# A change to a kernel

A Trainium2 kernel in raw Bass. Each change is traced through the code before it is run; then its result is given, and at the end why.

## The inputs

From the reference program:

~~~python
kernel_name = 'mk_dlrm_tower_d1_rec_r8_7f6306'
~~~

The reference program's inputs, by name, type and shape:

~~~text
r_dense_features: float32 [512, 128]
ids: int32 [512, 26]
tbl_0: float32 [125000, 128]
tbl_1: float32 [1000, 128]
tbl_2: float32 [12500, 128]
tbl_3: float32 [12500, 128]
tbl_4: float32 [12500, 128]
tbl_5: float32 [1250, 128]
tbl_6: float32 [1000, 128]
tbl_7: float32 [12500, 128]
tbl_8: float32 [12500, 128]
tbl_9: float32 [1250, 128]
tbl_10: float32 [12500, 128]
tbl_11: float32 [12500, 128]
tbl_12: float32 [1250, 128]
tbl_13: float32 [12500, 128]
tbl_14: float32 [1000, 128]
tbl_15: float32 [1250, 128]
tbl_16: float32 [1250, 128]
tbl_17: float32 [1250, 128]
tbl_18: float32 [1000, 128]
tbl_19: float32 [1000, 128]
tbl_20: float32 [1000, 128]
tbl_21: float32 [1000, 128]
tbl_22: float32 [1000, 128]
tbl_23: float32 [1250, 128]
tbl_24: float32 [1250, 128]
tbl_25: float32 [1250, 128]
W_top1: float32 [607, 512]
b_top1: float32 [512]
W_top2: float32 [512, 256]
b_top2: float32 [256]
W_top3: float32 [256, 1]
~~~

## The kernel

This version passes the check below.

~~~python
from contextlib import ExitStack
import concourse.bass as bass
from concourse import mybir
F32 = mybir.dt.float32
I32 = mybir.dt.int32
U32 = mybir.dt.uint32
F32R = mybir.dt.float32r
ALU = mybir.AluOpType
ACT = mybir.ActivationFunctionType
P = 128
B = 512
D = 128
F = 26
N = F + 1
TILES = B // P
H1, H2 = 512, 256
QUAD = 32
QUADS = P // QUAD
BLOCKS = P // QUADS
CHUNKS = 4
REPEAT = 5
ROWS = N + REPEAT
UNDER = [(0, 11, 5, ROWS), (1, 2, 1, ROWS), (2, 6, 1, ROWS), (3, 22, 1, ROWS)]
OVER = [(0, 1, 5, 7), (1, 12, 1, 15), (2, 17, 1, 21), (3, 7, 1, 10)]
TABLE_ROWS = [125000, 1000, 12500, 12500, 12500, 1250, 1000, 12500, 12500, 1250, 12500, 12500, 1250,
              12500, 1000, 1250, 1250, 1250, 1000, 1000, 1000, 1000, 1000, 1250, 1250, 1250]
LOOKED_UP = 10
TP = 125
SPREAD = 112
by_size = sorted(range(F), key=lambda f: TABLE_ROWS[f])
LOOKUPS = by_size[:LOOKED_UP]
GATHERED = by_size[LOOKED_UP:]
LAST = LOOKED_UP - 1
HALVED = LOOKED_UP - 2
DENSE_SLOT = REPEAT
GATHERED_SLOTS = list(range(DENSE_SLOT + 1, DENSE_SLOT + 1 + len(GATHERED)))
LOOKED_UP_SLOTS = [n for n in range(N) if n != DENSE_SLOT and n not in GATHERED_SLOTS]
SLOT_TABLE = [None] * N
for n, f in list(zip(GATHERED_SLOTS, GATHERED)) + list(zip(LOOKED_UP_SLOTS, LOOKUPS)):
    SLOT_TABLE[n] = f
NBLK = [TABLE_ROWS[f] // TP for f in LOOKUPS]
MAX_BLOCKS = max(NBLK)
SIZES = sorted(set(NBLK))
RAW = 3
PARTS = 2
HOT = 22
PER_COMPARE = 4
FIRST_COMPARE = 2
SUMS = 2
IDS = 3
FIRST_HOT = [sum(NBLK[:j]) for j in range(LOOKED_UP)]
BY_SCALAR = [2 if j < LAST else 3 for j in range(LOOKED_UP)]
BY_VECTOR = [n - m for n, m in zip(NBLK, BY_SCALAR)]
assert all(TABLE_ROWS[f] % TP == 0 for f in LOOKUPS)
PER_GROUP = 4
GROUPS = [GATHERED_SLOTS[a:a + PER_GROUP] for a in range(0, len(GATHERED), PER_GROUP)]
NG = len(GROUPS)
TURNS = [(t, g) for t in range(TILES) for g in range(NG)]
def runs(slots):
    out = []
    for i, n in enumerate(slots):
        if i and n == slots[i - 1] + 1:
            out[-1][2] = n + 1
        else:
            out.append([i, n, n + 1])
    return out
QUARTERS = H1 // P
WIDE = 2 * QUAD
BANKS = 4
RUN = BLOCKS // BANKS
PAIRS = P // 2
KEEP = 2
AHEAD = 3
WEIGHTS_FROM = 6
W1_PIECES = 2 + CHUNKS
W2_PIECES = QUARTERS // 2
TURN_AFTER = [1, 2, 3, 4, 5, 6, 7]
LOOK_TURNS = []
for j in range(HALVED):
    LOOK_TURNS += [("look", j)] + [("turn", n) for n, after in enumerate(TURN_AFTER) if after == j]
    if j == 0:
        LOOK_TURNS += [("dense", 0)]
ONE_BANK = 12
VECTOR_TURNS = [1, 7, 8, 9, 10, 12, 14]
TENSOR_STEPS = LOOK_TURNS + [
    ("look half", 0), ("turn", 7), ("products", 0), ("look half", 1), ("turn", 8), ("turn", 9), ("products", 1),
    ("turn", 10), ("most of layer1", 0), ("turn", 11), ("rest of layer1", 0), ("products", 2), ("turn", 12),
    ("layer2", 0), ("turn", 13), ("layer1", 1), ("turn", 14), ("most of layer1", 2), ("turn", 15),
    ("rest of layer1", 2), ("products", 3), ("layer3", 0), ("layer2", 1), ("layer2", 2), ("last layer1", 3),
    ("layer3", 1), ("layer2", 3), ("layer3", 2), ("layer3", 3),
]
VECTOR_STEPS = [
    ("turn", 7), ("products", 0), ("turn", 8), ("turn", 9), ("weights", 0), ("products", 1), ("turn", 10),
    ("turn", 12), ("products", 2), ("turn", 14), ("products", 3), ("layer2", 3), ("layer3", 0), ("layer3", 1),
    ("layer3", 2), ("layer3", 3),
]
SCALAR_STEPS = [
    ("products", 0), ("look half", 1), ("products", 1), ("turn", 11), ("layer1", 0), ("products", 2), ("turn", 13),
    ("layer2", 0), ("layer1", 1), ("turn", 15), ("layer1", 2), ("products", 3), ("layer2", 1), ("layer2", 2),
    ("layer1", 3), ("layer2", 3),
]
def product_rows():
    held = {}
    for k, m, step, rows in UNDER + OVER:
        for c in range(CHUNKS):
            for n in range(rows):
                held[c, QUAD * k + n] = (n if n < N else n - N, m + c * step)
    where, seen = {}, set()
    for at, (n, m) in sorted(held.items()):
        if n != m and (min(n, m), max(n, m)) not in seen:
            seen.add((min(n, m), max(n, m)))
            where[at] = (n, m)
    assert len(seen) == N * (N - 1) // 2
    return where
def dlrm_tower(nc, dense, idx_rows, ids_look, tables, w1, w2, small, out):
    with ExitStack() as ctx:
        def sb(name, shape, dt=F32):
            return ctx.enter_context(nc.sbuf_tensor(name, shape, dt))
        def psum(name, shape):
            return ctx.enter_context(nc.psum_tensor(name, shape, F32))
        def sem(name):
            return ctx.enter_context(nc.semaphore(name))
        idx = sb("idx", [P, TILES, F], I32)
        dense_rows = sb("dense_rows", [P, TILES, D])
        vecs = sb("vecs", [P, KEEP, NG, PER_GROUP, D])
        vecs_t = sb("vecs_t", [P, TILES, PAIRS, ROWS, 2])
        dense_t = sb("dense_t", [P, TILES, P])
        ident = sb("ident", [P, P])
        w1_sb = sb("w1_sb", [P, 2 + CHUNKS, H1])
        w2_sb = sb("w2_sb", [P, H1 // P, H2])
        small_sb = sb("small_sb", [P, 8])
        b1_col, b2_col, w3_col = small_sb[:, 0:4], small_sb[:, 4:6], small_sb[:, 6:8]
        shared = sb("shared", [P, 2, 2, B])
        prods = shared[:, 0].rearrange("p t (c r) -> p t c r", r=P)
        h1 = shared[:, 1].rearrange("p t (c r) -> p t c r", r=P)
        third = sb("third", [P, 2, B])
        def distance(j, i):
            return shared[0:TP, j % 2, i, :] if i < 2 else third[0:TP, j % 2, :]
        h2 = sb("h2", [P, TILES, H2 // P, P])
        ids_rows = sb("ids_rows", [LOOKED_UP, B], I32)
        ids_rows_f = sb("ids_rows_f", [LOOKED_UP, B], F32R)
        pick = sb("pick", [LOOKED_UP, LOOKED_UP, P], F32R)
        row_of = sb("row_of", [P, len(SIZES), MAX_BLOCKS])
        table = sb("table", [P, RAW, MAX_BLOCKS, D])
        table_hi = sb("table_hi", [P, PARTS, MAX_BLOCKS, D], F32R)
        table_lo = sb("table_lo", [P, PARTS, MAX_BLOCKS, D], F32R)
        one_hot = sb("one_hot", [P, HOT, B], F32R)
        one = sb("one", [P, 1])
        warm = sb("warm", [P, 1])
        y_sb = table[0:1, 0, 0:TILES, :].rearrange("p t d -> p (t d)")
        bank = psum("bank", [P, 2 * BANKS, 512])
        turned = [bank[:, 2 + i, :].rearrange("p (s r) -> p s r", r=P) for i in range(2)]
        gram_cols = bank[:, BANKS:, 0:2 * N * RUN].rearrange("p k (m b) -> p k m b", b=RUN)
        looked_up = [bank[:, j % SUMS, :] for j in range(LOOKED_UP)]
        ids_ps = [bank[:, BANKS + i, :] for i in range(IDS)]
        first_ids_for_act = bank[:, BANKS + IDS, :]
        h1_banks = [bank[:, i, :].rearrange("p (o r) -> p o r", r=P) for i in (1, BANKS + 2, BANKS + 3, 0)]
        def h1_ps(t, o):
            return h1_banks[o][:, 0, :] if t == TILES - 1 else h1_banks[0 if t % 2 else 3][:, o, :]
        def h2_ps(t, o):
            if t == TILES - 1 and o == 1:
                return bank[:, BANKS, 0:P]
            return turned[1][:, o + 2 if t == 2 else o, :]
        y_ps = bank[0:1, 2, :].rearrange("o (t r) -> o t r", r=P)
        last_y_ps = bank[0:1, BANKS + 1, 0:P]
        idx_in = sem("idx_in")
        dense_in = sem("dense_in")
        w_in = sem("w_in")
        row_in = sem("row_in")
        pick_ok = sem("pick_ok")
        row_f_ok = sem("row_f_ok")
        ids_ps_ok = sem("ids_ps_ok")
        dense_ok = sem("dense_ok")
        dense_out = sem("dense_out")
        half_ok = sem("half_ok")
        table_in = [sem(f"table_in{i}") for i in range(RAW)]
        rows_ok = sem("rows_ok")
        hi_ok = sem("hi_ok")
        lo_ok = sem("lo_ok")
        one_ok = sem("one_ok")
        hot_dve = sem("hot_dve")
        hot_act = sem("hot_act")
        distance_ok = sem("distance_ok")
        hot_used = sem("hot_used")
        look_out = sem("look_out")
        gathered = [[sem(f"gathered{t}_{g}") for g in range(NG)] for t in range(TILES)]
        ident_zero = sem("ident_zero")
        ident_ok = sem("ident_ok")
        w_dense_ok = sem("w_dense_ok")
        turned_ok = sem("turned_ok")
        slots_act = sem("slots_act")
        slots_dve = sem("slots_dve")
        gram_ok = sem("gram_ok")
        half_gram_ok = sem("half_gram_ok")
        prods_dve = sem("prods_dve")
        prods_act = sem("prods_act")
        h1_ok = sem("h1_ok")
        h1_out = sem("h1_out")
        h2_ok = sem("h2_ok")
        h2_out = sem("h2_out")
        h2_dve = sem("h2_dve")
        y_ok = sem("y_ok")
        y_out = sem("y_out")
        stored = sem("stored")
        BY_ENGINE = (QUADS // 2) * (len(UNDER) + len(OVER))
        EARLY = (QUADS // 2) * len(UNDER)
        def looked(j):
            return FIRST_HOT[j] + NBLK[j]
        def pieces(n):
            return len(runs(GROUPS[n % NG]))
        def bank_of_turn(n):
            return n % 2 if n < ONE_BANK else 0
        def outs(by_vector, n):
            return sum(pieces(i) for i in range(n + 1) if (i in VECTOR_TURNS) == by_vector)
        def turn_is_out(engine, n):
            if n in VECTOR_TURNS:
                engine.wait_ge(slots_dve, outs(True, n))
            else:
                engine.wait_ge(slots_act, outs(False, n))
        def tile_is_out(engine, t):
            n = NG * (t + 1) - 1
            engine.wait_ge(slots_dve, outs(True, n))
            engine.wait_ge(slots_act, outs(False, n))
            engine.wait_ge(dense_out, 2)
        def load_table(engine, j):
            f = LOOKUPS[j]
            rows = tables[f].rearrange("(p c) d -> p c d", p=TP)
            if j >= RAW:
                engine.wait_ge(lo_ok, j - RAW + 1)
            for a, b in [(0, SPREAD), (SPREAD, TP)]:
                engine.dma_start(table[a:b, j % RAW, 0:NBLK[j], :], rows[a:b]).then_inc(table_in[j % RAW], 16)
        def copy_slots(engine, copy, done, n):
            t, g = TURNS[n]
            engine.wait_ge(turned_ok, n + 1)
            slots = GROUPS[g]
            src = turned[bank_of_turn(n)].rearrange("d s (r x) -> d s r x", x=2)
            for i, a, b in runs(slots):
                copy(vecs_t[:, t, :, a:b, :].rearrange("d r s x -> d s r x"), src[:, i:i + b - a]).then_inc(done, 1)
        def move_products(copy, t, q, part, banks):
            k, m, step, rows = part
            g, x = q // 2, q % 2
            m += x * N
            at = WIDE * x + QUAD * g
            src = gram_cols[QUAD * q:QUAD * q + rows, banks, m:m + (CHUNKS - 1) * step + 1:step, :]
            dst = prods[QUAD * k:QUAD * k + rows, t % 2, :, at + RUN * banks.start:at + RUN * banks.stop]
            return copy(dst.rearrange("p c (k b) -> p c k b", b=RUN), src.rearrange("p k c b -> p c k b"))
        def copy_products(engine, copy, done, t, quads):
            whole = slice(0, BANKS)
            first = BY_ENGINE * t
            if t >= 2:
                engine.wait_ge(h1_ok, QUARTERS * (t - 1))
            if t == TILES - 1:
                engine.wait_ge(half_gram_ok, 1)
                for q in quads:
                    for part in UNDER:
                        move_products(copy, t, q, part, slice(0, BANKS // 2)).then_inc(done, 1)
                first += EARLY
                whole = slice(BANKS // 2, BANKS)
            engine.wait_ge(gram_ok, t + 1)
            for q in quads:
                for part in UNDER:
                    move_products(copy, t, q, part, whole).then_inc(done, 1)
            for i, q in enumerate(quads):
                for n, part in enumerate(OVER):
                    engine.wait_ge(done, first + len(UNDER) * i + n + 1)
                    move_products(copy, t, q, part, slice(0, BANKS)).then_inc(done, 1)
        def copied(t):
            return BY_ENGINE * (t + 1) + (EARLY if t == TILES - 1 else 0)
        block = ctx.enter_context(nc.Block())
        @block.sync
        def _(sp):
            sp.dma_start(idx[:], idx_rows).then_inc(idx_in, 16)
            load_table(sp, 0)
            load_table(sp, 1)
            sp.dma_start(dense_rows[:], dense).then_inc(dense_in, 16)
            load_table(sp, 2)
            for j in range(3, LOOKED_UP):
                load_table(sp, j)
            sp.dma_start(small_sb[:], small).then_inc(w_in, 16)
            for i in range(W1_PIECES + W2_PIECES):
                if i % 2 == 0:
                    t, g = TURNS[WEIGHTS_FROM + i // 2]
                    sp.wait_ge(gathered[t][g], 16 * PER_GROUP)
                if i < W1_PIECES:
                    sp.dma_start(w1_sb[:, i, :], w1[:, i, :]).then_inc(w_in, 16)
                else:
                    c = 2 * (i - W1_PIECES)
                    sp.dma_start(w2_sb[:, c:c + 2, :], w2[:, c:c + 2, :]).then_inc(w_in, 16)
            sp.wait_ge(y_out, TILES)
            sp.dma_start(out.rearrange("b o -> o b"), y_sb).then_inc(stored, 16)
            sp.wait_ge(stored, 16)
        @block.gpsimd
        def _(pool):
            def gather(t, g):
                n = NG * t + g
                if n > AHEAD:
                    pool.wait_ge(turned_ok, n - AHEAD)
                for i, s in enumerate(GROUPS[g]):
                    f = SLOT_TABLE[s]
                    nc.gpsimd.indirect_dma_start(
                        out=vecs[:, t % KEEP, g, i, :], out_offset=None, in_=tables[f],
                        in_offset=bass.IndirectOffsetOnAxis(
                            ap=idx[:, t, f:f + 1].bitcast(U32), axis=0),
                    ).then_inc(gathered[t][g], 16)
            nc.gpsimd.memset(ident[:], 0.0).then_inc(ident_zero, 1)
            pool.wait_ge(ident_zero, 1)
            nc.gpsimd.affine_select(out=ident[:], in_=ident[:], compare_op=ALU.not_equal, fill=1.0, base=0,
                                    pattern=[[-1, P]], channel_multiplier=1).then_inc(ident_ok, 1)
            for i, nb in enumerate(SIZES):
                nc.gpsimd.iota(row_of[:, i, 0:nb], pattern=[[1, nb]], base=0, channel_multiplier=nb,
                               allow_small_or_imprecise_dtypes=True).then_inc(rows_ok, 1)
            pool.wait_ge(idx_in, 16)
            for t, g in TURNS:
                gather(t, g)
        @block.tensor
        def _(pe):
            def pairs_copied(t):
                pe.wait_ge(prods_dve, copied(t))
                pe.wait_ge(prods_act, copied(t))
            def quarter1_dense(t, o):
                nc.tensor.matmul(h1_ps(t, o), w1_sb[:, 0, o * P:(o + 1) * P], dense_t[:, t, :], start=True, stop=False)
            def quarter1_pairs(t, o):
                for c in range(CHUNKS):
                    mm = nc.tensor.matmul(h1_ps(t, o), w1_sb[:, 2 + c, o * P:(o + 1) * P], prods[:, t % 2, c, :],
                                          start=False, stop=(c == CHUNKS - 1))
                mm.then_inc(h1_ok, 1)
            def mlp1(t, quarters):
                for o in quarters:
                    if o == 0:
                        pairs_copied(t)
                        if t == 0:
                            pe.wait_ge(w_in, 16 * (1 + W1_PIECES + W2_PIECES))
                            pe.wait_ge(w_dense_ok, 1)
                            pe.wait_ge(look_out, LOOKED_UP + SUMS)
                        else:
                            pe.wait_ge(h1_out, QUARTERS * (t - 1))
                    quarter1_dense(t, o)
                    quarter1_pairs(t, o)
            def mlp1_last():
                t = TILES - 1
                pe.wait_ge(h1_out, QUARTERS * (t - 1))
                quarter1_dense(t, 0)
                pairs_copied(t)
                quarter1_pairs(t, 0)
                for o in range(1, QUARTERS):
                    if o == QUARTERS - 1:
                        pe.wait_ge(h1_out, QUARTERS * t)
                    quarter1_dense(t, o)
                    quarter1_pairs(t, o)
            def mlp2(t):
                if t == 0:
                    turn_is_out(pe, ONE_BANK - 1)
                elif t != 2:
                    pe.wait_ge(h2_out, 2 * t)
                order = [(c, o) for c in range(QUARTERS) for o in range(2)] if t == TILES - 1 else \
                    [(c, o) for o in range(2) for c in range(QUARTERS)]
                for c, o in order:
                    if o == 0:
                        pe.wait_ge(h1_out, QUARTERS * t + c + 1)
                    mm = nc.tensor.matmul(h2_ps(t, o), w2_sb[:, c, o * P:(o + 1) * P], h1[:, t % 2, c, :],
                                          start=(c == 0), stop=(c == QUARTERS - 1))
                    if c == QUARTERS - 1:
                        mm.then_inc(h2_ok, 1)
            def mlp3(t):
                if t == 0:
                    turn_is_out(pe, len(TURNS) - 1)
                if t == TILES - 1:
                    pe.wait_ge(h2_dve, 1)
                    pe.wait_ge(h2_out, 2 * t + 1)
                else:
                    pe.wait_ge(h2_out, 2 * t + 2)
                to = last_y_ps if t == TILES - 1 else y_ps[:, t, :]
                for c in range(H2 // P):
                    mm = nc.tensor.matmul(to, w3_col[:, c:c + 1], h2[:, t, c, :], start=(c == 0),
                                          stop=(c == H2 // P - 1))
                mm.then_inc(y_ok, 1)
            def turn_dense():
                pe.wait_ge(ident_ok, 1)
                pe.wait_ge(dense_in, 16)
                for t in range(TILES):
                    mm = nc.tensor.transpose(turned[1][:, t, :], dense_rows[:, t, :], ident[:])
                mm.then_inc(dense_ok, 1)
            def turn(n):
                t, g = TURNS[n]
                pe.wait_ge(gathered[t][g], 16 * PER_GROUP)
                if n == 1:
                    pe.wait_ge(dense_out, 2)
                if n >= 2:
                    turn_is_out(pe, n - 1 if n > ONE_BANK else n - 2)
                for i in range(PER_GROUP):
                    mm = nc.tensor.transpose(turned[bank_of_turn(n)][:, i, :], vecs[:, t % KEEP, g, i, :], ident[:])
                mm.then_inc(turned_ok, 1)
            def spread_ids(j, to):
                nc.tensor.matmul(to, pick[:, j, :], ids_rows_f[:], start=True, stop=True).then_inc(ids_ps_ok, 1)
            def spread_first_ids():
                pe.wait_ge(pick_ok, 1)
                pe.wait_ge(row_f_ok, 1)
                spread_ids(0, ids_ps[0])
                spread_ids(0, first_ids_for_act)
                spread_ids(1, ids_ps[1])
            def spread_next_ids(j):
                if j == 0:
                    spread_ids(2, ids_ps[2])
                if j + IDS < LOOKED_UP:
                    pe.wait_ge(hot_dve, sum(BY_VECTOR[:j + 1]))
                    pe.wait_ge(distance_ok, sum(BY_SCALAR[:j + 1]))
                    spread_ids(j + IDS, ids_ps[j % IDS])
            def look_up(j):
                if j >= SUMS:
                    pe.wait_ge(look_out, j - SUMS + 1)
                pe.wait_ge(hi_ok, j + 1)
                for c in range(NBLK[j]):
                    k = FIRST_HOT[j] + c
                    if c < BY_VECTOR[j]:
                        pe.wait_ge(hot_dve, sum(BY_VECTOR[:j]) + c + 1)
                    else:
                        pe.wait_ge(hot_act, sum(BY_SCALAR[:j]) + c - BY_VECTOR[j] + 1)
                    nc.tensor.matmul(looked_up[j], table_hi[0:TP, j % PARTS, c, :], one_hot[0:TP, k % HOT, :],
                                     start=(c == 0), stop=False)
                spread_next_ids(j)
                pe.wait_ge(lo_ok, j + 1)
                for c in range(NBLK[j]):
                    k = FIRST_HOT[j] + c
                    nc.tensor.matmul(looked_up[j], table_lo[0:TP, j % PARTS, c, :], one_hot[0:TP, k % HOT, :],
                                     start=False, stop=(c == NBLK[j] - 1)).then_inc(hot_used, 1)
            def look_up_half(j, h):
                samples = slice(B // 2 * h, B // 2 * (h + 1))
                sums = looked_up[j][:, 0:B // 2]
                pe.wait_ge(look_out, j - SUMS + 1 + h * SUMS)
                if h == 0:
                    pe.wait_ge(hi_ok, j + 1)
                    if j == LAST:
                        pe.wait_ge(lo_ok, j + 1)
                parts = [(c, part) for c in range(NBLK[j]) for part in range(2)] if j == LAST else \
                    [(c, part) for part in range(2) for c in range(NBLK[j])]
                for n, (c, part) in enumerate(parts):
                    k = FIRST_HOT[j] + c
                    if h == 0 and part == 0 and c < BY_VECTOR[j]:
                        pe.wait_ge(hot_dve, sum(BY_VECTOR[:j]) + c + 1)
                    elif h == 0 and part == 0:
                        pe.wait_ge(hot_act, sum(BY_SCALAR[:j]) + c - BY_VECTOR[j] + 1)
                    elif h == 0 and c == 0:
                        pe.wait_ge(lo_ok, j + 1)
                    table_part = (table_hi, table_lo)[part]
                    mm = nc.tensor.matmul(sums, table_part[0:TP, j % PARTS, c, :], one_hot[0:TP, k % HOT, samples],
                                          start=(n == 0), stop=(n == len(parts) - 1))
                mm.then_inc(half_ok, 1)
            def products(t):
                tile_is_out(pe, t)
                pe.wait_ge(look_out, LOOKED_UP + SUMS * (t // 2))
                if t >= 1:
                    pe.wait_ge(prods_dve, BY_ENGINE * t)
                    pe.wait_ge(prods_act, BY_ENGINE * t)
                for b in range(BLOCKS):
                    for g in range(P // WIDE):
                        first = BLOCKS * g + b // 2 * 2
                        both = vecs_t[:, t, first:first + 2, :, b % 2]
                        mm = nc.tensor.matmul(gram_cols[WIDE * g:WIDE * (g + 1), b // RUN, :, b % RUN],
                                              both.rearrange("p x s -> p (x s)"), both[:, :, 0:N],
                                              start=True, stop=True)
                    if t == TILES - 1 and b == BLOCKS // 2 - 1:
                        mm.then_inc(half_gram_ok, 1)
                mm.then_inc(gram_ok, 1)
            spread_first_ids()
            for step, i in TENSOR_STEPS:
                if step == "turn":
                    turn(i)
                elif step == "dense":
                    turn_dense()
                elif step == "look":
                    look_up(i)
                elif step == "look half":
                    for j in range(HALVED, LOOKED_UP):
                        look_up_half(j, i)
                elif step == "products":
                    products(i)
                elif step == "layer1":
                    mlp1(i, range(QUARTERS))
                elif step == "most of layer1":
                    mlp1(i, range(QUARTERS - 1))
                elif step == "rest of layer1":
                    mlp1(i, range(QUARTERS - 1, QUARTERS))
                elif step == "last layer1":
                    mlp1_last()
                elif step == "layer2":
                    mlp2(i)
                else:
                    mlp3(i)
        @block.vector
        def _(dve):
            def copy_y(t):
                dve.wait_ge(y_ok, TILES if t == TILES - 1 else TILES - 1)
                y = y_sb[:, t * P:(t + 1) * P].rearrange("o (b x y) -> o x b y", x=2, y=2)
                y_from = last_y_ps if t == TILES - 1 else y_ps[:, t, :]
                nc.vector.tensor_copy(y, y_from.rearrange("o (x b y) -> o x b y", x=2, y=2)).then_inc(y_out, 1)
            def last_relu2():
                t, o = TILES - 1, 1
                dve.wait_ge(h2_ok, 2 * t + o + 1)
                nc.vector.tensor_scalar(h2[:, t, o, :], h2_ps(t, o), b2_col[:, o:o + 1], 0.0, ALU.add, ALU.max)\
                    .then_inc(h2_dve, 1)
            def make_one_hot(j):
                dve.wait_ge(ids_ps_ok, j + 2 if j else 1)
                if j:
                    dve.wait_ge(distance_ok, sum(BY_SCALAR[:j + 1]))
                c = 0
                while c < BY_VECTOR[j]:
                    k = FIRST_HOT[j] + c
                    n = min(PER_COMPARE if j else FIRST_COMPARE, BY_VECTOR[j] - c, HOT - k % HOT)
                    if k + n > HOT:
                        dve.wait_ge(hot_used, k + n - HOT)
                    ids = ids_ps[j % IDS][0:TP, :].unsqueeze(1)
                    rows = row_of[0:TP, SIZES.index(NBLK[j]), c:c + n].unsqueeze(2)
                    nc.vector.tensor_tensor(one_hot[0:TP, k % HOT:k % HOT + n, :], ids.to_broadcast([TP, n, B]),
                                            rows.to_broadcast([TP, n, B]), ALU.is_equal).then_inc(hot_dve, n)
                    c += n
                    if j == LAST and c == PER_COMPARE:
                        split_table(j)
            def split_table(j):
                dve.wait_ge(hi_ok, j + 1)
                if j >= PARTS:
                    dve.wait_ge(hot_used, looked(j - PARTS))
                nc.vector.tensor_tensor(table_lo[0:TP, j % PARTS, 0:NBLK[j], :], table[0:TP, j % RAW, 0:NBLK[j], :],
                                        table_hi[0:TP, j % PARTS, 0:NBLK[j], :].bitcast(F32),
                                        ALU.subtract).then_inc(lo_ok, 1)
            nc.vector.memset(one[:], 1.0).then_inc(one_ok, 1)
            dve.wait_ge(ident_ok, 1)
            nc.vector.tensor_copy(pick[:], ident[0:LOOKED_UP, 0:LOOKED_UP].unsqueeze(2).to_broadcast(
                [LOOKED_UP, LOOKED_UP, P])).then_inc(pick_ok, 1)
            dve.wait_ge(rows_ok, len(SIZES))
            for j in range(LOOKED_UP):
                make_one_hot(j)
                for n, after in enumerate(TURN_AFTER):
                    if after == j - 2 and n in VECTOR_TURNS:
                        copy_slots(dve, nc.vector.tensor_copy, slots_dve, n)
                if j < LAST:
                    split_table(j)
            for step, i in VECTOR_STEPS:
                if step == "turn":
                    copy_slots(dve, nc.vector.tensor_copy, slots_dve, i)
                elif step == "products":
                    copy_products(dve, nc.vector.tensor_copy, prods_dve, i, [0, 1])
                elif step == "weights":
                    dve.wait_ge(w_in, 16 * (1 + W1_PIECES + W2_PIECES))
                    nc.vector.tensor_tensor(w1_sb[:, 0, :], w1_sb[:, 0, :], w1_sb[:, 1, :], ALU.add)\
                        .then_inc(w_dense_ok, 1)
                elif step == "layer2":
                    last_relu2()
                else:
                    copy_y(i)
        @block.scalar
        def _(act):
            def relu1(t):
                if t == 0:
                    act.wait_ge(w_in, 16 * (1 + W1_PIECES + W2_PIECES))
                if t >= 2:
                    act.wait_ge(h2_ok, 2 * (t - 1))
                if t < TILES - 1:
                    act.wait_ge(h1_ok, QUARTERS * (t + 1))
                for o in range(QUARTERS):
                    if t == TILES - 1:
                        act.wait_ge(h1_ok, QUARTERS * t + o + 1)
                    nc.scalar.activation(h1[:, t % 2, o, :], h1_ps(t, o), ACT.Relu,
                                         bias=b1_col[:, o:o + 1]).then_inc(h1_out, 1)
            def relu2(t):
                halves = 1 if t == TILES - 1 else 2
                act.wait_ge(h2_ok, 6 if t == 1 else 2 * t + halves)
                for o in range(halves):
                    nc.scalar.activation(h2[:, t, o, :], h2_ps(t, o), ACT.Relu,
                                         bias=b2_col[:, o:o + 1]).then_inc(h2_out, 1)
            def table_hi_part(j):
                act.wait_ge(table_in[j % RAW], 32 * (j // RAW + 1))
                if j >= PARTS:
                    act.wait_ge(hot_used, looked(j - PARTS))
                nc.scalar.copy(table_hi[0:TP, j % PARTS, 0:NBLK[j], :], table[0:TP, j % RAW, 0:NBLK[j], :])\
                    .then_inc(hi_ok, 1)
            def move_sums(j, tiles, sums):
                s = LOOKED_UP_SLOTS[j]
                again = s + N if s < REPEAT else s
                slots = vecs_t[:, tiles, :, s:again + 1:N, :].rearrange("p t r s x -> p s (t r) x")
                sums = sums.rearrange("p (s r x) -> p s r x", s=1, x=2)
                nc.scalar.copy(slots, sums.to_broadcast(slots.shape)).then_inc(look_out, 1)
            def slots_of_lookup(j):
                act.wait_ge(hot_used, looked(j))
                move_sums(j, slice(0, TILES), looked_up[j])
            def slots_of_half(j, h):
                act.wait_ge(half_ok, SUMS * h + j - HALVED + 1)
                move_sums(j, slice(TILES // 2 * h, TILES // 2 * (h + 1)), looked_up[j][:, 0:B // 2])
            def copy_dense():
                act.wait_ge(dense_ok, 1)
                slot = vecs_t[:, :, :, DENSE_SLOT:DENSE_SLOT + 1, :].rearrange("p t r s x -> p s (t r) x")
                nc.scalar.copy(slot, turned[1].rearrange("p t (r s x) -> p s (t r) x", s=1, x=2)).then_inc(dense_out, 1)
                nc.scalar.copy(dense_t[:].rearrange("d t (x b y) -> d t x b y", x=2, y=2),
                               turned[1].rearrange("d t (b x y) -> d t x b y", x=2, y=2)).then_inc(dense_out, 1)
            def make_distances(j):
                if j == 0:
                    act.wait_ge(rows_ok, len(SIZES))
                act.wait_ge(ids_ps_ok, j + 2)
                ids = ids_ps[j % IDS] if j else first_ids_for_act
                for i in range(BY_SCALAR[j]):
                    c = BY_VECTOR[j] + i
                    if j >= 2 and i < BY_SCALAR[j - 2]:
                        act.wait_ge(hot_act, sum(BY_SCALAR[:j - 2]) + i + 1)
                    at = row_of[0:TP, SIZES.index(NBLK[j]), c:c + 1]
                    nc.scalar.activation(distance(j, i), ids[0:TP, :], ACT.Square, bias=at,
                                         scale=-1.0).then_inc(distance_ok, 1)
            def make_one_hot_blocks(j):
                for i in range(BY_SCALAR[j]):
                    k = FIRST_HOT[j] + BY_VECTOR[j] + i
                    act.wait_ge(distance_ok, sum(BY_SCALAR[:j]) + i + 1)
                    if k >= HOT:
                        act.wait_ge(hot_used, k - HOT + 1)
                    nc.scalar.activation(one_hot[0:TP, k % HOT, :], distance(j, i), ACT.Relu,
                                         bias=one[0:TP], scale=-1.0).then_inc(hot_act, 1)
            act.dma_start(ids_rows[:], ids_look).then_inc(row_in, 16)
            act.wait_ge(one_ok, 1)
            nc.scalar.activation(warm[:], one[:], ACT.Relu)
            act.wait_ge(row_in, 16)
            nc.scalar.copy(ids_rows_f[:], ids_rows[:]).then_inc(row_f_ok, 1)
            table_hi_part(0)
            make_distances(0)
            make_one_hot_blocks(0)
            make_distances(1)
            table_hi_part(1)
            make_distances(2)
            make_one_hot_blocks(1)
            for j in range(LOOKED_UP):
                if j < HALVED:
                    slots_of_lookup(j)
                else:
                    slots_of_half(j, 0)
                if j + PARTS < LOOKED_UP:
                    table_hi_part(j + PARTS)
                    if j + IDS < LOOKED_UP:
                        make_distances(j + IDS)
                    make_one_hot_blocks(j + PARTS)
                if j == 0:
                    copy_dense()
                for n, after in enumerate(TURN_AFTER):
                    if after == j and n not in VECTOR_TURNS:
                        copy_slots(act, nc.scalar.copy, slots_act, n)
            for step, t in SCALAR_STEPS:
                if step == "turn":
                    copy_slots(act, nc.scalar.copy, slots_act, t)
                elif step == "look half":
                    for j in range(HALVED, LOOKED_UP):
                        slots_of_half(j, t)
                elif step == "products":
                    copy_products(act, nc.scalar.copy, prods_act, t, [2, 3])
                elif step == "layer1":
                    relu1(t)
                else:
                    relu2(t)
def kernel(**inputs):
    import numpy as np
    import concourse.bacc as bacc
    from concourse.bass_utils import run_bass_kernel_spmd
    nc = bacc.Bacc("TRN2", target_bir_lowering=False, num_devices=1)
    arrays = {}
    def given(name, a):
        a = np.ascontiguousarray(a)
        arrays[name] = a
        return nc.dram_tensor(name, a.shape, mybir.dt.from_np(a.dtype), kind="ExternalInput").ap()
    w = np.asarray(inputs["W_top1"])
    w1 = np.zeros((P, 2 + CHUNKS, H1), w.dtype)
    w1[:, 0] = w[0:D]
    w1[:, 1] = w[w.shape[0] - D:]
    number = {}
    for n in range(N):
        for m in range(n + 1, N):
            number[n, m] = len(number)
    feature = [0 if n == DENSE_SLOT else 1 + SLOT_TABLE[n] for n in range(N)]
    for (c, p), pair in product_rows().items():
        w1[p, 2 + c] = w[D + number[tuple(sorted(feature[s] for s in pair))]]
    w2 = np.asarray(inputs["W_top2"]).reshape(H1 // P, P, H2).transpose(1, 0, 2)
    cols = [np.asarray(inputs[k]).reshape(-1, P).T for k in ("b_top1", "b_top2", "W_top3")]
    ids = np.asarray(inputs["ids"])
    dense = given("dense", np.asarray(inputs["r_dense_features"]).reshape(TILES, P, D).transpose(1, 0, 2))
    idx_rows = given("idx_rows", ids.reshape(TILES, P, F).transpose(1, 0, 2))
    ids_look = given("ids_look", ids.T[LOOKUPS].reshape(LOOKED_UP, B))
    tables = [given(f"tbl_{f}", inputs[f"tbl_{f}"]) for f in range(F)]
    w1 = given("w1", w1)
    w2 = given("w2", w2)
    small = given("small", np.concatenate(cols, axis=1))
    out = nc.dram_tensor("y", (B, 1), F32, kind="ExternalOutput").ap()
    dlrm_tower(nc, dense, idx_rows, ids_look, tables, w1, w2, small, out)
    r = run_bass_kernel_spmd(nc, [arrays], core_ids=[0])
    return r.results[0]["y"]
~~~

## The check

Each version is built for the chip and then run in the instruction-level simulator with its race detector on. The run must end, and the outputs must be finite and agree with the reference within bounds. A version can fail by a data race, a semaphore race, a deadlock, NaN or inf, wrong values, a read of memory that it has not written, or a refusal by the build. The simulator fills memory that was never written with NaN and refuses most reads of bytes that still belong to an earlier tile.

## Change 1, to the kernel above

~~~diff
--- before.py
+++ after.py
@@ -70,6 +70,7 @@
 RUN = BLOCKS // BANKS
 PAIRS = P // 2
 KEEP = 2
+SP_ROWS = 6
 AHEAD = 3
 WEIGHTS_FROM = 6
 W1_PIECES = 2 + CHUNKS
@@ -112,7 +113,7 @@
             where[at] = (n, m)
     assert len(seen) == N * (N - 1) // 2
     return where
-def dlrm_tower(nc, dense, idx_rows, ids_look, tables, w1, w2, small, out):
+def dlrm_tower(nc, dense, idx_rows, ids_look, ids_sp, tables, w1, w2, small, out):
     with ExitStack() as ctx:
         def sb(name, shape, dt=F32):
             return ctx.enter_context(nc.sbuf_tensor(name, shape, dt))
@@ -145,6 +146,8 @@
         table_hi = sb("table_hi", [P, PARTS, MAX_BLOCKS, D], F32R)
         table_lo = sb("table_lo", [P, PARTS, MAX_BLOCKS, D], F32R)
         one_hot = sb("one_hot", [P, HOT, B], F32R)
+        sp_ids = sb("sp_ids", [1, P], I32)
+        sp_rows = sb("sp_rows", [P, D])
         one = sb("one", [P, 1])
         warm = sb("warm", [P, 1])
         y_sb = table[0:1, 0, 0:TILES, :].rearrange("p t d -> p (t d)")
@@ -166,6 +169,8 @@
         idx_in = sem("idx_in")
         dense_in = sem("dense_in")
         w_in = sem("w_in")
+        sp_ids_in = sem("sp_ids_in")
+        sp_rows_in = sem("sp_rows_in")
         row_in = sem("row_in")
         pick_ok = sem("pick_ok")
         row_f_ok = sem("row_f_ok")
@@ -269,13 +274,22 @@
         block = ctx.enter_context(nc.Block())
         @block.sync
         def _(sp):
+            def fetch_rows(a, b):
+                f = GATHERED[-1]
+                for i in range(a, b):
+                    row = sp.value_load(sp_ids[0:1, i:i + 1], min_val=0, max_val=TABLE_ROWS[f] - 1)
+                    sp.dma_start(sp_rows[i:i + 1, :], tables[f][bass.ds(row, 1), :]).then_inc(sp_rows_in, 16)
             sp.dma_start(idx[:], idx_rows).then_inc(idx_in, 16)
+            sp.dma_start(sp_ids[:], ids_sp).then_inc(sp_ids_in, 16)
             load_table(sp, 0)
             load_table(sp, 1)
             sp.dma_start(dense_rows[:], dense).then_inc(dense_in, 16)
             load_table(sp, 2)
+            sp.wait_ge(sp_ids_in, 16)
             for j in range(3, LOOKED_UP):
+                fetch_rows(SP_ROWS * (j - 3), SP_ROWS * (j - 2))
                 load_table(sp, j)
+            fetch_rows(SP_ROWS * (LOOKED_UP - 3), P)
             sp.dma_start(small_sb[:], small).then_inc(w_in, 16)
             for i in range(W1_PIECES + W2_PIECES):
                 if i % 2 == 0:
@@ -677,11 +691,12 @@
     dense = given("dense", np.asarray(inputs["r_dense_features"]).reshape(TILES, P, D).transpose(1, 0, 2))
     idx_rows = given("idx_rows", ids.reshape(TILES, P, F).transpose(1, 0, 2))
     ids_look = given("ids_look", ids.T[LOOKUPS].reshape(LOOKED_UP, B))
+    ids_sp = given("ids_sp", ids[B - P:, GATHERED[-1]].reshape(1, P))
     tables = [given(f"tbl_{f}", inputs[f"tbl_{f}"]) for f in range(F)]
     w1 = given("w1", w1)
     w2 = given("w2", w2)
     small = given("small", np.concatenate(cols, axis=1))
     out = nc.dram_tensor("y", (B, 1), F32, kind="ExternalOutput").ap()
-    dlrm_tower(nc, dense, idx_rows, ids_look, tables, w1, w2, small, out)
+    dlrm_tower(nc, dense, idx_rows, ids_look, ids_sp, tables, w1, w2, small, out)
     r = run_bass_kernel_spmd(nc, [arrays], core_ids=[0])
     return r.results[0]["y"]
~~~

### Trace

1. The diff, in order.
 - `SP_ROWS = 6`: a new constant.
 - `dlrm_tower` gains a parameter `ids_sp` between `ids_look` and `tables`.
 - SBUF gains `sp_ids` [1, 128] I32 and `sp_rows` [128, 128] F32.
 - Semaphores `sp_ids_in` and `sp_rows_in` are added.
 - The sync block gains `fetch_rows`, a DMA of `ids_sp` into `sp_ids`, a wait, a fetch before each `load_table(sp, j)` for j from 3, and a last fetch up to row P.
 - The host adds `ids_sp` and passes it on.
 - No PSUM bank, pool tag or existing index changes.

2. Space. The passing allocation is close to the limit, so bytes per partition are added.
 - The tables have eight sizes of 1000 and then 1250s, so `NBLK` is eight 8s and two 10s, `MAX_BLOCKS` is 10, `len(SIZES)` is 2 and `NG` is 4.
 - `idx` 416, `dense_rows` 2048, `vecs` 16384, `vecs_t` 65536, `dense_t` 2048, `ident` 512: 86944.
 - `w1_sb` 12288, `w2_sb` 4096, `small_sb` 32, `shared` 8192, `third` 4096, `h2` 4096: 119744.
 - `ids_rows` 2048, `ids_rows_f` 2048, `pick` 5120, `row_of` 80: 129040.
 - `table` 15360, `table_hi` 10240, `table_lo` 10240, `one_hot` 45056, `one` and `warm` 8: 209944.
 - The new tensors cost 512 + 512, since a one-partition tensor still reserves its bytes on every partition. The total is 210968.
 - The Trainium skill's SBUF page gives about 208 KiB usable, 212992 bytes. About 2024 bytes remain, and rounding the few small tensors to 32 bytes costs under 100. It fits.

3. Semaphore count. Sixteen `gathered`, three `table_in` and some forty single names make roughly sixty; two more stay far below the 256 that the Trainium skill's overview gives per NeuronCore.

4. Host side and argument order. Does the call match? Both lists read `dense, idx_rows, ids_look, ids_sp, tables`. `GATHERED` is the tail of `by_size`, so `GATHERED[-1]` is feature 0 with 125000 rows. `ids[B - P:, 0]` has 128 values; `.reshape(1, P)` matches `sp_ids`. The element type is that of `idx_rows`, which already goes into an I32 tensor without a cast, so this plain DMA on SP needs none either.

5. Who writes `sp_ids` before it is read? `sp.dma_start(sp_ids[:], ids_sp).then_inc(sp_ids_in, 16)` writes all 128 words. The first `value_load` comes after `sp.wait_ge(sp_ids_in, 16)`, on the same sequencer. That semaphore has one increment of 16 and one wait of 16, so no other DMA can fill the count. The Trainium skill's DMA page says that only the full 16 means the data landed, and 16 is the value waited for. The read is of written and landed bytes.

6. Row ranges by hand.
 - j = 3: `fetch_rows(0, 6)`, rows 0 to 5.
 - j = 6: `fetch_rows(18, 24)`.
 - j = 9: `fetch_rows(36, 42)`.
 - Final: `SP_ROWS * (10 - 3)` = 42, so `fetch_rows(42, 128)`.
 The union is 0 to 127 with no repeat. `sp_ids[0:1, i:i + 1]` ends at 127 and `sp_rows[i:i + 1, :]` at partition 127; both are inside.

7. The dynamic source. Can `tables[f][bass.ds(row, 1), :]` leave the table? The bounds are 0 and 124999, and the ids are the same ones with which the Pool gather indexes table 0 for tile 3. The shape is [1, 128] on both sides, F32 to F32. It is a plain, uncast DMA on SP, which the DMA page assigns to the hardware path. One row is one 512-byte run, so descriptor counts are tiny.

8. Registers. Could 128 unrolled `value_load` calls exhaust the sequencer's registers? Each value is used by the DMA on the next line and never again. The kernel is built with `bacc.Bacc`, whose layer does register allocation, so live ranges of one instruction can share registers. Nothing printed keeps a value alive longer. The exact behaviour of the allocator is not printed.

9. Data races of the new writes. Each fetch writes a different partition of `sp_rows`, so two in flight never touch the same bytes. A search for readers finds none: no engine reads `sp_rows`, and the matmuls and copies still use `vecs`, which Pool gathers in full. Table 0 in DRAM is only read by both paths. `sp_rows` and `sp_ids` are tensors of their own, with no alias such as `y_sb` has in `table`.

10. `sp_rows_in` climbs to 128 × 16 = 2048 and has no wait. Could that be a semaphore race? A race needs a wait that different increments may meet; none exists here. Nothing clears it in the code either. The fetches still have no wait of their own before the end: the final `sp.wait_ge(stored, 16)` counts only the store's increment. No printed read depends on their landing. The Trainium skill does not say what an unawaited DMA does at kernel end; this stays as a small residual doubt.

11. Deadlock from SP's new order. `load_table(sp, 3)` waits for `lo_ok` ≥ 1, made by `split_table(0)`, which needs `hi_ok` 1 and so table 0, loaded before the new wait. `sp_ids_in` depends only on its own DMA. Each fetch waits on no engine. Later, `load_table(sp, 9)` wants `lo_ok` 7, needing tables 0 to 6, all issued earlier. The 86 late fetches delay `small_sb` and the weights, whose consumers wait on `w_in` ≥ 16 × 9 (1 + 6 + 2); that count is still produced by exactly nine DMAs. Delay, with no cycle.

12. Do existing waits rely on SP's timing? Table DMAs keep `table_in[j % RAW]` and the `lo_ok` gate on reuse; the weights keep their `gathered` gates. The two half-loads of one table still total 32, and the next use of that slot is issued only after `lo_ok`, which follows the full count. Later issue weakens none of these.

13. Weighing. The new work is a dead side fetch: the output path is unchanged. The riskiest access is the register read of `sp_ids`, closed by `sp.wait_ge(sp_ids_in, 16)`; space fits with about 2 KB left. Residual doubts are register allocation over 128 loads and the unawaited `sp_rows_in`. The forecast is a pass, with right values and added SP time.

Verdict before the run: it passes the check (chance of passing: 80 in 100).

### Result

The version failed with a semaphore race.

~~~text
SemaphoreRace: The program ends on core 0 but no engine of the core is ordered after these semaphore increments. Wait for each on core 0 before the program ends (a plain Pool drain also waits for Pool's own DMAs):
  semaphore $104 sp_rows_in: SP (I-75) (incremented it to 16), SP (I-89) (incremented it to 32), SP (I-103) (incremented it to 48), 124 more, and last SP (I-1874) (incremented it to 2048)
~~~

## Trying a fix

Step 10 found it: `sp_rows_in` has no wait. The message rejects that at program end, from SP's increments to 16, 32 and 48 through 2048, the 128th. The final wait counts only `stored`. SP needs one wait for the full 16 * P, placed last so nothing earlier is held up.

~~~diff
--- before.py
+++ after.py
@@ -304,4 +304,5 @@
             sp.dma_start(out.rearrange("b o -> o b"), y_sb).then_inc(stored, 16)
             sp.wait_ge(stored, 16)
+            sp.wait_ge(sp_rows_in, 16 * P)
         @block.gpsimd
         def _(pool):
~~~

The wait asks for 2048, which is exactly the sum of 128 increments of 16, so it passes only when every fetch has landed, and all increments are ordered before SP ends. All fetches are issued earlier on SP and wait on no other engine, so no cycle arises. No memory is added. The remaining risk is a value comparison that the first failure hid, but nothing reads `sp_rows`. Chance of passing: 95 in 100.

The patched version passed the check.

The run confirms that waiting for 2048 on `sp_rows_in` satisfies the check with all 128 fetches kept, and that no second fault was hidden; the patched version was not run on a chip. The patch cures the fault: SP cannot end before the rows land. It gives up only the freedom to finish while a fetch is in flight. `sp_ids_in` already has its wait, so no other place needs mending.

## Why change 1 failed

The rule comes from the message: before the program ends, some engine must be ordered after each DMA's semaphore increment. The store's wait is on `stored`; the message shows that it did not stand in for the increments of `sp_rows_in`. Before the change SP had no row fetches, and its last DMA had its own wait. The runs do not show whether a late row or increment could reach a following program on a chip.

The trace in hindsight. Step 10 looked at the exact place and dismissed it: "A race needs a wait that different increments may meet; none exists here." It took one form of semaphore race for the only form. Its next sentences even state that the fetches have no wait of their own before the end, then leave it as "a small residual doubt".

The printed code gave the contrast. `out` has no reader on the core either, yet SP ends with `sp.wait_ge(stored, 16)` for its store; a search of the failing version for `wait_ge(sp_rows_in` finds nothing, and that line is what the patched version adds.

Step 9's finding that nothing reads `sp_rows` is right, but it excludes only a data race on a reader. Step 13 repeats step 10's error by ranking the unawaited semaphore as residual. The byte total of step 2, the row ranges of step 6 and the nine `w_in` DMAs of step 11 recount correctly.

To carry over. When a change adds DMAs with a completion semaphore, look for a wait on that semaphore's final count that orders some engine after them before the program ends, even if nothing reads the destination. By the message, a plain Pool drain also serves for Pool's own DMAs.
